# A change to a kernel

A Trainium2 kernel in raw Bass. Each change is traced through the code before it is run; then its result is given, and at the end why.

## The inputs

From the reference program:

~~~python
kernel_name = 'mk_decoder_preln_d2_seqx_r4_e1f229'
~~~

The reference program's inputs, by name, type and shape:

~~~text
x: float32 [8, 512, 256]
ctx_1024: float32 [8, 64, 256]
mask_Bx1xSxS2_bk1: bool [8, 1, 512, 64]
L0_attn_w_q: float32 [256, 1024]
L0_attn_w_k: float32 [256, 1024]
L0_attn_w_v: float32 [256, 1024]
L0_attn_w_proj: float32 [1024, 256]
L0_attn_b_proj: float32 [256]
L0_attn_ln_gamma: float32 [256]
L0_attn_ln_beta: float32 [256]
L0_xattn_Wq: float32 [256, 256]
L0_xattn_bq: float32 [256]
L0_xattn_Wk: float32 [256, 256]
L0_xattn_bk: float32 [256]
L0_xattn_Wv: float32 [256, 256]
L0_xattn_bv: float32 [256]
L0_ffn_W1: float32 [8, 1024, 256]
L0_ffn_b1: float32 [8, 1024]
L0_ffn_W2: float32 [8, 256, 1024]
L0_ffn_b2: float32 [8, 256]
L1_attn_gate_norm_w: float32 [256]
L1_attn_gate_in_norm_w: float32 [256]
L1_attn_gate_w: float32 [8, 256]
L1_attn_gp_norm_w: float32 [8, 256]
L1_attn_gp_w: float32 [8, 1024, 256]
L1_attn_dp_norm_w: float32 [8, 512]
L1_attn_dp_w: float32 [8, 256, 512]
L1_xattn_Wq: float32 [256, 256]
L1_xattn_bq: float32 [256]
L1_xattn_Wk: float32 [256, 256]
L1_xattn_bk: float32 [256]
L1_xattn_Wv: float32 [256, 256]
L1_xattn_bv: float32 [256]
L1_xattn_Wo: float32 [256, 256]
L1_xattn_bo: float32 [256]
L1_ffn_w1: float32 [1024, 256]
L1_ffn_b1: float32 [1024]
L1_ffn_w2: float32 [256, 1024]
L1_ffn_b2: float32 [256]
~~~

## The kernel

This version passes the check below. Parts that the changes do not touch are left out, as marked.

~~~python
from contextlib import ExitStack
import numpy as np
import concourse.bass as bass
from concourse import mybir
F32 = mybir.dt.float32
F16 = mybir.dt.float16
BF16 = mybir.dt.bfloat16
I32 = mybir.dt.int32
U32 = mybir.dt.uint32
U8 = mybir.dt.uint8
ALU = mybir.AluOpType
ACT = mybir.ActivationFunctionType
AX = mybir.AxisListType
# ... lines 14 to 16 left out
P = 128
B, S, D = 8, 512, 256
TT = S // P
NT = B * TT
DC = D // P
SK = 64
# ... lines 23 to 27 left out
        self.X = self.sb("X", [P, NT + TT, D], F32)
        self.ident = self.sb("ident", [P, P], F32)
        self.ident16 = self.sb("ident16", [P, P], BF16)
        self.ones_row = self.sb("ones_row", [1, P], F32)
        self.row_stats, self.mean_var = self.sb("row_stats", [P, NT, 6], F32), self.sb("mean_var", [P, NT, 2], F32)
        self.ps = ctx.enter_context(nc.psum_tensor("ps", [P, 8, 512], F32))
    def sb(self, name, shape, dt, ctx=None):
        return (ctx or self.ctx).enter_context(self.nc.sbuf_tensor(name, shape, dt))
    def sem(self, name, ctx=None):
        return (ctx or self.ctx).enter_context(self.nc.semaphore(name))
# ... lines 38 to 46 left out
    def __init__(self, core, ctx, tag, eps, tiles=TT):
        self.core, self.eps = core, eps
# ... lines 49 to 95 left out
        self.core, self.n = core, n
# ... lines 97 to 101 left out
    def turn(self, pe, column):
        nc, ident = self.core.nc, self.core.ident
        pe.wait_ge(self.ready, 1)
        pe.sem_inc(self.ready, -1)
        nc.tensor.transpose(self.columns, column, ident[:]).then_inc(self.turned, 1)
# ... lines 107 to 145 left out
def self_attention(core, x, w_q, w_k, w_v, w_proj, b_proj, gamma, beta):
    nc, X, ps, ident = core.nc, core.X, core.ps, core.ident
    H, HD = 16, 64
    HH = H * HD
    HC = HH // P
    KT = TT
    HALF = S // 2
    QB = S // HD
# ... lines 154 to 156 left out
    with ExitStack() as ctx:
        sb = lambda name, shape, dt=F32: core.sb(f"a_{name}", shape, dt, ctx)
        sem = lambda name: core.sem(f"a_{name}", ctx)
# ... lines 160 to 164 left out
        power, up, down = sb("power", [P, 3], I32), sb("up", [P, 3], I32), sb("down", [P, 3], I32)
# ... lines 166 to 179 left out
        top = sb("top", [P, 2, QB])
# ... lines 181 to 183 left out
        probs = sb("probs", [P, 2, KT, S])
# ... lines 185 to 190 left out
        w_loaded = [lasting(f"w_loaded{i}") for i in range(3)]
# ... lines 192 to 211 left out
        ROW, ST, AV, JOB = 0, 2, 5, 6
# ... lines 213 to 215 left out
        TURN = {(2 * c + 3) % H: c for c in range(HC)}
# ... lines 217 to 228 left out
        bank_of = {job: n % 2 for n, job in enumerate(in_order)}
        st_bank = lambda n: ST + (1 if n == H * KT - 1 else n % 3)
        st_free = {H * KT - 1: 2, 1: 2}
        with nc.Block() as block:
# ... lines 233 to 523 left out
            def _(dve):
# ... lines 525 to 565 left out
                def divide(h):
                    dve.wait_ge(av_full, 1)
                    dve.sem_inc(av_full, -1)
                    sums = ps[:, AV, 0:TT * (HD + 1)].rearrange("p (t d) -> p t d", d=HD + 1)
# ... lines 570 to 596 left out
                def batch(b, finish, more):
                    for h in range(H):
                        c = h // 2
                        before = (h - 1) % H
# ... lines 601 to 690 left out
                flat = lambda w, i: w[:, i].rearrange("p c n -> p (c n)")
# ... lines 692 to 724 left out
            def _(pool):
                each = lambda vec: vec[:].unsqueeze(1).broadcast_to([P, TT // 2, D])
                halves = (slice(0, TT // 2), slice(TT // 2, TT))
                def base(half):
# ... lines 729 to 733 left out
                    tiles = halves[half]
# ... lines 735 to 743 left out
                def diagonals(c, part):
# ... lines 745 to 748 left out
                    for i in range(2):
                        other = slice((1 - i) * HD, (2 - i) * HD)
                        made = nc.gpsimd.tensor_tensor(
# ... lines 752 to 807 left out
class LookAhead:
    def __init__(self, core, ctx, tag, bank):
        self.core, self.bank = core, bank
# ... lines 811 to 815 left out
        self.turned_out = core.sem(f"{tag}_turned_out", ctx)
    def rows(self, dve, b):
        ln, X = self.ln, self.core.X
# ... lines 819 to 825 left out
    def turn(self, pe):
        pe.wait_ge(self.rows_made, 1)
        pe.sem_inc(self.rows_made, -1)
        for c in range(DC):
            if c:
                pe.wait_ge(self.turned_out, 1)
                pe.sem_inc(self.turned_out, -1)
            self.turn_chunk(c)
        pe.wait_ge(self.turned_out, 1)
        pe.sem_inc(self.turned_out, -1)
    def turn_chunk(self, c, bank=None):
        nc, ps, bank = self.core.nc, self.core.ps, self.bank if bank is None else bank
# ... lines 838 to 844 left out
    def chunk_out(self, act, c, bank=None):
        act.wait_ge(self.turned, 1)
        act.sem_inc(self.turned, -1)
# ... lines 848 to 860 stand in the diff
        self.outbox = routes.outbox
# ... lines 862 to 882 stand in the diff
        nc.gpsimd.memset(self.all16[:], 1.0)
        nc.gpsimd.memset(self.upto[:], 1.0)
        pool.drain()
        nc.gpsimd.affine_select(out=self.upto[:], in_=self.upto[:], compare_op=ALU.is_ge, fill=0.0, base=0,
                                pattern=[[1, P]], channel_multiplier=-1)
        pool.drain().then_inc(self.made, 1)
    def numbers(self, dve):
        nc = self.core.nc
        nc.vector.memset(self.ones_col[:], 1.0)
        nc.vector.memset(self.carry[:], 0.0)
        dve.wait_ge(self.made, 1)
        dve.sem_inc(self.made, -1)
        nc.vector.tensor_copy(self.number[:], self.counting[:])
        for i in range(self.K):
            nc.vector.memset(self.share[:, i, NT:], 0.0)
            nc.vector.memset(self.slot[:, i, NT:], self.ROWS)
        dve.drain()
# ... lines 900 to 985 stand in the diff
                    in_=self.u[:, t, :], in_offset=None, bounds_check=self.ROWS - 1, oob_is_err=False).then_inc(self.sent, 16)
def middle(core, gate, context, w_q, b_q, w_k, b_k, w_v, b_v, w_1, b_1, w_2, b_2, gate_norm, gate_in_norm, gate_w):
    nc, X, ps, ident, ident16 = core.nc, core.X, core.ps, core.ident, core.ident16
# ... lines 989 to 991 left out
    FC = F // P
    BANKS, EARLY = 8, 6
# ... lines 994 to 1000 stand in the diff
        sbf = lambda name, shape, dt=F32: core.sb(f"f_{name}", shape, dt, ctx)
        sem = lambda name: core.sem(f"c_{name}", ctx)
        lasting = lambda name: core.sem(f"c_{name}")
        ln = LayerNorm(core, ctx, "c_ln", 1e-5, NT)
        shift = sb("shift", [P, NT])
# ... lines 1006 to 1015 left out
        top, sums, inv = sb("top", [P, TT]), sb("sums", [P, 2, TT]), sb("inv", [P, TT])
        probs = sb("probs", [P, TT, SK])
# ... lines 1018 to 1030 left out
        square, root_half, root_tmp, root = (sbg(n, [P, 4, TT]) for n in ("square", "root_half", "root_tmp", "root"))
# ... lines 1032 to 1039 left out
        ones = sbg("ones", [P, P])
# ... lines 1041 to 1044 left out
        up, minus_up = sbg("up", [P, 1]), sbg("minus_up", [P, 1])
        semg = lambda name: core.sem(f"gate_{name}", ctx)
        gate_loaded = core.sem("gate_loaded")
# ... lines 1048 to 1053 stand in the diff
        free = [sem(f"free{i}") for i in range(BANKS)]
        w_round, v_made = sem("w_round"), sem("v_made")
        pre_full, pre_out, v_full, cols_full, cols_out = (
            sem(n) for n in ("pre_full", "pre_out", "v_full", "cols_full", "cols_out"))
        normed, rows_made, rows_turned, rows_out = (sem(n) for n in ("normed", "rows_made", "rows_turned", "rows_out"))
        sc_full, less_top, exp_pe, exp_dve = (sem(n) for n in ("sc_full", "less_top", "exp_pe", "exp_dve"))
# ... lines 1060 to 1095 left out
        bank_of = {job: n % BANKS for n, job in enumerate(in_order)}
        with nc.Block() as block:
            @block.sync
            def _(sp):
# ... lines 1100 to 1111 left out
                for g in range(B):
                    if g >= 2:
                        sp.wait_ge(w_used, 1)
                        sp.sem_inc(w_used, -1)
                    sp.dma_start(w2[:, g % 2], w_2[g].rearrange("(c p) o -> p c o", p=P)).then_inc(w_loaded[g % 2], 16)
                    sp.dma_start(w1[:, g % 2, :, 0:D], w_1[g].rearrange("(c p) h -> p c h", p=P)).then_inc(w_loaded[g % 2], 16)
                    if g == 1:
# ... lines 1119 to 1124 left out
                        sp.dma_start(gate.outbox[gate.ROWS:gate.ROWS + 1, :], zeros[0:1, 0:D]).then_inc(gate.zeroed, 16)
                sp.wait_ge(w_used, 2)
                sp.sem_inc(w_used, -2)
# ... lines 1128 to 1131 left out
            def _(pool):
# ... lines 1133 to 1136 left out
                for b in range(B):
                    if b >= 2:
                        pool.wait_ge(b1_used, 1)
                        pool.sem_inc(b1_used, -1)
                    nc.gpsimd.tensor_copy(w1[:, b % 2, :, D:D + 1], b1_col[:, b * FC:(b + 1) * FC].unsqueeze(2)).then_inc(b1_set, 1)
# ... lines 1142 to 1148 stand in the diff
            @block.tensor
            def _(pe):
                def take(bank):
# ... lines 1152 to 1170 left out
                def scores(b, bank):
# ... lines 1172 to 1174 left out
                    for t in range(TT):
                        dst = ps[:, bank, t * SK:(t + 1) * SK]
# ... lines 1177 to 1212 left out
                def pair(g, m):
# ... lines 1214 to 1258 left out
                def gate_rows(b):
# ... lines 1260 to 1263 left out
                    for t in range(TT):
                        for c in range(DC):
                            at = (t * DC + c) * P
# ... lines 1267 to 1350 left out
                for b in range(B + GATE_STEPS):
# ... lines 1352 to 1365 left out
                    if 0 <= b - GATES < B:
                        gates(b - GATES)
                    if 1 <= b <= B:
                        for m in range(DC):
                            outputs(b - 1, m)
                    if b == CHOICE + 1:
# ... lines 1372 to 1378 stand in the diff
                        turn_back(b - 1, 0)
                        turn_back(b - 1, 1)
                    if b < B:
                        pair(b, 1)
# ... lines 1383 to 1392 left out
            def _(act):
                def early_out(dst, src, job, column=None):
                    act.wait_ge(pre_full, 1)
                    act.sem_inc(pre_full, -1)
                    if column is None:
                        nc.scalar.activation(dst, src, ACT.Copy).then_inc(free[early_bank[job]], 1)
                    else:
                        nc.scalar.activation(dst, src, ACT.Identity, bias=column).then_inc(free[early_bank[job]], 1)
# ... lines 1401 to 1424 left out
                def powers(b):
# ... lines 1426 to 1445 left out
                def pair_turned(g, m):
# ... lines 1447 to 1453 left out
                    if m:
                        act.sem_inc(w_used, 1)
                        act.sem_inc(b1_used, 1)
                def wT_turned(g):
# ... lines 1458 to 1460 left out
                    nc.scalar.activation(wT[:].rearrange("p c h -> p (c h)"), ps[:, bank, :], ACT.Copy).then_inc(free[bank], 1)
# ... lines 1462 to 1468 left out
                def experts_rows(b):
# ... lines 1470 to 1473 left out
                    act.drain().then_inc(u_made, 1)
                def square(b):
                    act.wait_ge(v_ready, 1)
                    act.sem_inc(v_ready, -1)
                    for t in range(TT):
                        nc.scalar.activation(g_junk[:, t * D:(t + 1) * D], g_v[:, t, :], ACT.Square, accum_out=squares[:, b % 2, t:t + 1])
                    act.drain().then_inc(squared, 1)
                def quantise(b):
# ... lines 1482 to 1484 left out
                    for t in range(TT):
                        nc.scalar.activation(a[:, t, :], a[:, t, :], ACT.Identity, scale=per[:, b % 2, t:t + 1], bias=up[:])
                    act.drain()
# ... lines 1488 to 1493 stand in the diff
                    act.sem_inc(r_turned, -1)
                    nc.scalar.activation(g_rT[:].rearrange("p t c q -> p (t c q)"), ps16(bank), ACT.Copy).then_inc(free[bank], 1)
                    act.drain().then_inc(r_out, 1)
# ... lines 1497 to 1503 left out
                nc.scalar.activation(b2_col[:], ps[:, cols, B * FC:B * (FC + DC)], ACT.Copy).then_inc(free[cols], 1)
# ... lines 1505 to 1521 left out
                for b in range(B + GATE_STEPS):
# ... lines 1523 to 1528 left out
                            f_rows_out(b - 1, c)
                    if b < B:
                        w2_out(b, 2)
# ... lines 1532 to 1537 stand in the diff
                        for m in range(DC):
                            outputs_out(b - 1, m)
                    if b < B:
                        pair_turned(b, 0)
                    if b > B and b - ROOTS < B:
# ... lines 1543 to 1549 stand in the diff
                    if b + 2 < B:
                        for c in range(DC):
# ... lines 1552 to 1564 left out
            def _(dve):
# ... lines 1566 to 1568 left out
                def less_maximum(bank):
                    dve.wait_ge(sc_full, 1)
                    dve.sem_inc(sc_full, -1)
                    rows = ps[:, bank, 0:TT * SK].rearrange("p (t k) -> p t k", k=SK)
                    nc.vector.tensor_reduce(top[:], rows, AX.X, ALU.max)
                    dve.drain()
                    nc.vector.tensor_tensor(probs[:], rows, top[:].unsqueeze(2).broadcast_to([P, TT, SK]),
                                            ALU.subtract).then_inc(free[bank], 1)
                    dve.drain().then_inc(less_top, 1)
# ... lines 1578 to 1591 left out
                def gate_values(b):
# ... lines 1593 to 1596 left out
                    for t in range(TT):
                        n = b * TT + t
# ... lines 1599 to 1604 stand in the diff
                def gate_roots(b):
                    j, seq = b % 2, slice(b * TT, (b + 1) * TT)
                    nc.vector.tensor_scalar(square[:, 0, :], mean_var[:, seq, 1], 1e-5, None, ALU.add)
                    dve.drain()
                    nc.vector.reciprocal(inverse[:], square[:, 0, :])
# ... lines 1610 to 1612 left out
                    nc.vector.tensor_scalar(square[:, 1, :], scale2[:], 1e-8, None, ALU.add)
# ... lines 1614 to 1731 left out
                for i in range(B // 2):
# ... lines 1733 to 1735 left out
                    nc.vector.tensor_tensor(v[:, 2 * i:2 * i + 2, :], ps[0:SK, bank, :].rearrange("p (j d) -> p j d", d=D),
                                            bv_row[0:SK, :].unsqueeze(1).broadcast_to([SK, 2, D]), ALU.add).then_inc(free[bank], 1)
# ... lines 1738 to 1743 left out
                for b in range(B + GATE_STEPS):
# ... lines 1745 to 1755 left out
                    if 0 <= b - GATES < B:
                        gate_logits(b - GATES)
                    if b == CHOICE:
                        gate.less_maximum(dve, 0)
                    if 0 <= b - ROOTS and b < B:
                        gate_roots(b - ROOTS)
                    if 0 <= b - VALUES < B:
# ... lines 1763 to 1768 stand in the diff
    nc.vector.tensor_scalar(peak, peak, 1e-5, None, ALU.max)
    dve.drain()
    nc.vector.reciprocal(per_step, peak)
# ... lines 1772 to 1775 left out
    for t in range(TT):
        part, factor = scale_tile(t)
        nc.vector.tensor_scalar(part, part, factor, ROUND, ALU.mult, ALU.add)
    dve.drain()
class Routes:
    def __init__(self, core, ctx):
        self.core = core
        self.K = 2
        self.ROWS = NT * P
        self.outbox = core.nc.dram_tensor("expert_out", (self.ROWS + 1, D), F32, kind="Internal").ap()
        self.slot = core.sb("m_slot", [P, self.K, NT + 2 * TT], U32, ctx)
        self.share = core.sb("m_share", [P, self.K, NT + 2 * TT], F32, ctx)
    def prepare(self, ctx):
        self.got = self.core.sb("b_got", [P, self.K, TT, D], F32, ctx)
        self.slot_now = self.core.sb("b_slot_now", [P, self.K, TT], U32, ctx)
        self.fetched = [[self.core.sem(f"b_fetched{i}{t}") for t in range(TT)] for i in range(self.K)]
        self.used = self.core.sem("b_used", ctx)
    def choose(self, pool, b, first=False):
        if not first:
            pool.wait_ge(self.used, self.K * TT)
            pool.sem_inc(self.used, -(self.K * TT))
        self.core.nc.gpsimd.tensor_copy(self.slot_now[:], self.slot[:, :, bass.ds(b * TT, TT)])
        pool.drain()
    def fetch(self, pool, choices):
        for i in choices:
            for t in range(TT):
                self.core.nc.gpsimd.indirect_dma_start(
                    out=self.got[:, i, t, :], out_offset=None, in_=self.outbox,
                    in_offset=bass.IndirectOffsetOnAxis(ap=self.slot_now[:, i, t:t + 1], axis=0),
                    bounds_check=self.ROWS, oob_is_err=False).then_inc(self.fetched[i][t], 16)
    def add(self, dve, b, choices=range(2)):
# ... lines 1807 to 1818 left out
def experts(core, routes, gate, up_norm, up_w, down_norm, down_w):
    nc, X, ps, ident, ident16 = core.nc, core.X, core.ps, core.ident, core.ident16
    E, I, K = 8, 512, 2
    ROOM = min(int(I * 1.5), NT * P // E)
    ROWS = E * ROOM
# ... lines 1824 to 1827 left out
    O = 2 * I
    OC, IC = O // P, I // P
    ps16 = lambda i: ps[:, i, :].bitcast(BF16)
    with ExitStack() as outer:
        upT = core.sb("m_upT", [P, E, DC, O], BF16, outer)
        downT = core.sb("m_downT", [P, E, IC, D], BF16, outer)
        w_mean = core.sb("m_w_mean", [P, E, 2], F32, outer)
        with ExitStack() as ctx:
            sb = lambda name, shape, dt=F32: core.sb(f"g_{name}", shape, dt, ctx)
# ... lines 1837 to 1874 stand in the diff
                            flat = w.rearrange("p c n -> p (c n)")
                            nc.scalar.activation(junk[:, 0:flat.shape[1]], flat, ACT.Abs, accum_out=w_sum[:, j, i:i + 1])
                            act.drain()
                        act.drain().then_inc(w_part, 1)
                    def turned_out(e):
                        for i in range(3):
# ... lines 1881 to 1962 stand in the diff
            sb = lambda name, shape, dt=F32: core.sb(f"e_{name}", shape, dt, ctx)
            sem = lambda name: core.sem(f"e_{name}", ctx)
            lasting = lambda name: core.sem(f"e_{name}")
            x_in = sb("x_in", [P, 2, RT, D])
            up_n, down_n = sb("up_n", [P, E, D]), sb("down_n", [P, E, I])
            junk = sb("junk", [P, 2 * I], BF16)
# ... lines 1969 to 1986 left out
            with nc.Block() as block:
                @block.sync
                def _(sp):
                    def load(e, j):
                        sp.dma_start(x_in[:, j], inbox[bass.ds(e * ROOM, ROOM), :].rearrange("(t p) d -> p t d", p=P)).then_inc(x_loaded[j], 16)
                    def store(e):
                        sp.wait_ge(c_made, RT)
                        sp.sem_inc(c_made, -RT)
                        sp.dma_start(outbox[bass.ds(e * ROOM, ROOM), :].rearrange("(t p) d -> p t d", p=P), c_out[:]).then_inc(c_stored, 16)
# ... lines 1996 to 2092 left out
                def _(pe):
                    def turn_rows():
                        pe.wait_ge(r_made, 1)
                        pe.sem_inc(r_made, -1)
                        for t in range(RT):
                            for c in range(DC):
                                at = (t * DC + c) * P
# ... lines 2100 to 2103 left out
                    def up(e, t):
# ... lines 2105 to 2111 left out
                    def turn_hidden():
                        pe.wait_ge(r2_made, 1)
                        pe.sem_inc(r2_made, -1)
                        for i in range(2):
                            for t in (2 * i, 2 * i + 1):
                                for c in range(IC):
                                    at = ((t % 2) * IC + c) * P
                                    last = nc.tensor.transpose(ps16(R2T + i)[:, at:at + P], r2[:, t, c * P:(c + 1) * P], ident16[:])
                            last.then_inc(r2_turned, 1)
                    def down(e):
# ... lines 2122 to 2153 left out
                def _(dve):
# ... lines 2155 to 2173 left out
                    def weigh(e, j, tiles):
# ... lines 2175 to 2178 left out
                        part = slice(tiles[0], tiles[-1] + 1)
# ... lines 2180 to 2219 left out
def masked_attention(core, routes, next_weights, context, mask, w_q, b_q, w_k, b_k, w_v, b_v, w_o, b_o):
    nc, X, ps, ident = core.nc, core.X, core.ps, core.ident
    H = 16
    HD = D // H
# ... lines 2224 to 2226 left out
    PC = H * SK // P
    with ExitStack() as ctx:
        sb = lambda name, shape, dt=F32: core.sb(f"x_{name}", shape, dt, ctx)
        sem = lambda name: core.sem(f"x_{name}", ctx)
# ... lines 2231 to 2246 left out
        top, inv = sb("top", [P, 2, H]), sb("inv", [P, PC, 2])
# ... lines 2248 to 2256 left out
        sc_full, sc_taken, top_made, less_top, powers = (sem(n) for n in ("sc_full", "sc_taken", "top_made", "less_top", "powers"))
        pT_full, pT_out, av_full, o_made = (sem(n) for n in ("pT_full", "pT_out", "av_full", "o_made"))
        oT_full, oT_out, out_full, out_done = (sem(n) for n in ("oT_full", "oT_out", "out_full", "out_done"))
        SC, PT, AV, OT, OUT, MISC = 0, 2, 4, 5, 6, 7
# ... lines 2261 to 2304 left out
                def less_maximum(t):
                    pool.wait_ge(top_made, 1)
                    pool.sem_inc(top_made, -1)
                    nc.gpsimd.tensor_tensor(s[:, t % 2], s[:, t % 2], top[:, t % 2].unsqueeze(2).broadcast_to([P, H, SK]),
                                            ALU.subtract).then_inc(less_top, 1)
# ... lines 2310 to 2459 left out
                def power(t):
                    act.wait_ge(less_top, 1)
                    act.sem_inc(less_top, -1)
                    flat = s[:, t % 2].rearrange("p h k -> p (h k)")
                    nc.scalar.activation(flat, flat, ACT.Exp).then_inc(powers, 1)
# ... lines 2465 to 2625 left out
def quantised_pair(core, weights, result):
    nc, X, ps, ident, ident16 = core.nc, core.X, core.ps, core.ident, core.ident16
    F, FC = weights.F, weights.FC
    EPS = 1e-8
    ps16 = lambda i: ps[:, i, :].bitcast(BF16)
    w1, w2, b1_rows, b2_rows = weights.w1, weights.w2, weights.b1_rows, weights.b2_rows
    loaded, LOADS = weights.loaded, weights.LOADS
    with ExitStack() as ctx:
        sb = lambda name, shape, dt=F32: core.sb(f"q_{name}", shape, dt, ctx)
        sem = lambda name: core.sem(f"q_{name}", ctx)
# ... lines 2636 to 2638 left out
        up, minus_up = sb("up", [P, 1]), sb("minus_up", [P, 1])
# ... lines 2640 to 2655 left out
        per_made, w1_whole, w2_whole, w_turned, w_out = (
            sem(n) for n in ("per_made", "w1_whole", "w2_whole", "w_turned", "w_out"))
        b_full, b_out, x_scaled = sem("b_full"), sem("b_out"), sem("x_scaled")
        turned, turned_out = sem("turned"), sem("turned_out")
# ... lines 2660 to 2666 left out
        ROWS, TURN, OUT, BACK = 4, 2, 4, 6
# ... lines 2668 to 3002 left out
        core = Core(nc, ctx)
# ... lines 3004 to 3032 left out
~~~

## The check

Each version is built for the chip and then run in the instruction-level simulator with its race detector on. The run must end, and the outputs must be finite and agree with the reference within bounds. A version can fail by a data race, a semaphore race, a deadlock, NaN or inf, wrong values, a read of memory that it has not written, or a refusal by the build. The simulator fills memory that was never written with NaN and refuses most reads of bytes that still belong to an earlier tile.

## Change 1, to the kernel above

~~~diff
--- before.py
+++ after.py
@@ -848,13 +848,15 @@
         self.core.nc.scalar.activation(self.xnT[:, c, :], self.core.ps[:, self.bank if bank is None else bank, :],
                                        ACT.Copy).then_inc(self.turned_out, 1)
 class GateRows:
-    E, K, HALVES = 8, 2, 2
-    HALF = NT // HALVES
+    E, K = 8, 2
+    SEQUENCES = (3, B - 3)
+    TILES = tuple(TT * n for n in SEQUENCES)
+    ROOM_T = max(TILES)
     def __init__(self, core, routes, ctx):
         self.core, self.slot, self.share = core, routes.slot, routes.share
         sb = lambda name, shape, dt=F32: core.sb(f"gate_{name}", shape, dt, ctx)
         sem = lambda name: core.sem(f"gate_{name}", ctx)
-        E, K, HALF = self.E, self.K, self.HALF
+        E, K, T = self.E, self.K, self.ROOM_T
         self.ROOM = min(int(512 * 1.5), NT * P // E)
         self.ROWS = E * self.ROOM
         assert K == routes.K and self.ROWS == routes.ROWS
@@ -862,21 +864,23 @@
         self.inbox = core.nc.dram_tensor("expert_in", (self.ROWS, D), F32, kind="Internal").ap()
         self.u = sb("u", [P, NT, D])
         self.logits = sb("logits", [P, NT, E])
-        self.probs, self.hot, self.place, self.before = (sb(n, [P, HALF, E]) for n in ("probs", "hot", "place", "before"))
-        self.kept = [sb(f"kept{i}", [P, HALF, E]) for i in range(K)]
-        self.kept16 = sb("kept16", [P, HALF, E], BF16)
-        self.best, self.best_at, self.best_no = sb("best", [P, HALF, 8]), sb("best_at", [P, HALF, 8], U32), sb("best_no", [P, HALF, 8])
-        self.top, self.sums, self.ones_col = (sb(n, [P, HALF]) for n in ("top", "sums", "ones_col"))
+        self.probs, self.hot, self.before = (sb(n, [P, T, E]) for n in ("probs", "hot", "before"))
+        self.place = self.probs
+        self.kept = [sb(f"kept{i}", [P, T, E]) for i in range(K)]
+        self.kept16 = sb("kept16", [P, T, E], BF16)
+        self.best, self.best_at, self.best_no = sb("best", [P, T, 8]), sb("best_at", [P, T, 8], U32), sb("best_no", [P, T, K])
+        self.top, self.sums, self.ones_col = (sb(n, [P, T]) for n in ("top", "sums", "ones_col"))
         self.counting, self.number, self.base = sb("counting", [P, E], I32), sb("number", [P, E]), sb("base", [P, E])
-        self.carry = sb("carry", [P, self.HALVES + 1, E])
+        self.carry = sb("carry", [P, len(self.TILES) + 1, E])
         self.upto, self.all16 = sb("upto", [P, P], BF16), sb("all16", [P, P], BF16)
         self.made, self.less_top, self.powers = sem("made"), sem("less_top"), sem("powers")
         self.kept_made, self.counts_full, self.slots_made = sem("kept_made"), sem("counts_full"), sem("slots_made")
         self.zeroed, self.sent = core.sem("gate_zeroed"), core.sem("gate_sent")
-        self.every = lambda x: x.unsqueeze(2).broadcast_to([P, HALF, E])
-        self.each = lambda x: x.unsqueeze(1).broadcast_to([P, HALF, E])
+        self.every = lambda x: x.unsqueeze(2).broadcast_to([P, x.shape[1], E])
+        self.each = lambda x, n: x.unsqueeze(1).broadcast_to([P, n, E])
     def tiles(self, h):
-        return slice(h * self.HALF, (h + 1) * self.HALF)
+        first = sum(self.TILES[:h])
+        return slice(first, first + self.TILES[h])
     def masks(self, pool):
         nc = self.core.nc
         nc.gpsimd.iota(self.counting[:], pattern=[[1, self.E]], base=0, channel_multiplier=0)
@@ -900,86 +904,90 @@
         nc.vector.tensor_scalar(self.base[:], self.number[:], float(self.ROOM), -float(self.ROWS), ALU.mult, ALU.add)
         dve.drain()
     def less_maximum(self, dve, h):
-        nc, logits = self.core.nc, self.logits[:, self.tiles(h), :]
+        nc, logits, top = self.core.nc, self.logits[:, self.tiles(h), :], self.top[:, 0:self.TILES[h]]
         dve.drain()
-        nc.vector.tensor_reduce(self.top[:], logits, AX.X, ALU.max)
+        nc.vector.tensor_reduce(top, logits, AX.X, ALU.max)
         dve.drain()
-        nc.vector.tensor_tensor(logits, logits, self.every(self.top[:]), ALU.subtract).then_inc(self.less_top, 1)
+        nc.vector.tensor_tensor(logits, logits, self.every(top), ALU.subtract).then_inc(self.less_top, 1)
     def power(self, act, h):
         act.wait_ge(self.less_top, 1)
         act.sem_inc(self.less_top, -1)
-        self.core.nc.scalar.activation(self.probs[:], self.logits[:, self.tiles(h), :], ACT.Exp).then_inc(self.powers, 1)
+        self.core.nc.scalar.activation(self.probs[:, 0:self.TILES[h], :], self.logits[:, self.tiles(h), :], ACT.Exp).then_inc(self.powers, 1)
     def choose(self, dve, h):
-        nc, probs, best, share = self.core.nc, self.probs, self.best, self.share
+        nc, share, n = self.core.nc, self.share, self.TILES[h]
+        probs, best, hot, sums, top = (x[:, 0:n] for x in (self.probs, self.best, self.hot, self.sums, self.top))
+        best_at, best_no = self.best_at[:, 0:n], self.best_no[:, 0:n]
         dve.wait_ge(self.powers, 1)
         dve.sem_inc(self.powers, -1)
-        nc.vector.tensor_reduce(self.sums[:], probs[:], AX.X, ALU.add)
+        nc.vector.tensor_reduce(sums, probs, AX.X, ALU.add)
         dve.drain()
-        nc.vector.reciprocal(self.sums[:], self.sums[:])
+        nc.vector.reciprocal(sums, sums)
         dve.drain()
-        nc.vector.tensor_tensor(probs[:], probs[:], self.every(self.sums[:]), ALU.mult)
+        nc.vector.tensor_tensor(probs, probs, self.every(sums), ALU.mult)
         dve.drain()
-        for t in range(self.HALF):
+        for t in range(n):
             nc.vector.max(best[:, t, :], probs[:, t, :])
         dve.drain()
-        for t in range(self.HALF):
-            nc.vector.max_index(self.best_at[:, t, :], best[:, t, :], probs[:, t, :])
+        for t in range(n):
+            nc.vector.max_index(best_at[:, t, :], best[:, t, :], probs[:, t, :])
         dve.drain()
-        nc.vector.tensor_copy(self.best_no[:], self.best_at[:])
+        nc.vector.tensor_copy(best_no, best_at[:, :, 0:self.K])
         for i in range(self.K):
             nc.vector.tensor_copy(share[:, i, self.tiles(h)], best[:, :, i])
         dve.drain()
         for i in range(self.K):
-            nc.vector.tensor_tensor(self.hot[:], self.each(self.number[:]), self.every(self.best_no[:, :, i]), ALU.is_equal)
-            nc.vector.tensor_scalar(self.top[:], best[:, :, i], 0.0, None, ALU.is_gt)
+            nc.vector.tensor_tensor(hot, self.each(self.number[:], n), self.every(best_no[:, :, i]), ALU.is_equal)
+            nc.vector.tensor_scalar(top, best[:, :, i], 0.0, None, ALU.is_gt)
             dve.drain()
-            nc.vector.tensor_tensor(self.kept[i][:], self.hot[:], self.every(self.top[:]), ALU.mult)
+            nc.vector.tensor_tensor(self.kept[i][:, 0:n], hot, self.every(top), ALU.mult)
             dve.drain()
-        nc.vector.tensor_tensor(self.kept16[:], self.kept[0][:], self.kept[1][:], ALU.add).then_inc(self.kept_made, 1)
-    def count(self, pe, bank):
-        nc, ps, N = self.core.nc, self.core.ps, self.HALF * self.E
-        kept = self.kept16[:].rearrange("p t e -> p (t e)")
+        nc.vector.tensor_tensor(self.kept16[:, 0:n], self.kept[0][:, 0:n], self.kept[1][:, 0:n], ALU.add).then_inc(self.kept_made, 1)
+    def count(self, pe, h, bank):
+        nc, ps, N = self.core.nc, self.core.ps, self.TILES[h] * self.E
+        kept = self.kept16[:, 0:self.TILES[h], :].rearrange("p t e -> p (t e)")
         nc.tensor.matmul(ps[:, bank, 0:N], self.upto[:], kept, start=True, stop=True)
         nc.tensor.matmul(ps[:, bank, N:2 * N], self.all16[:], kept, start=True, stop=True).then_inc(self.counts_full, 1)
     def slots(self, dve, h, bank, bank_free=None):
-        nc, ps, N, E, HALF = self.core.nc, self.core.ps, self.HALF * self.E, self.E, self.HALF
-        place, before, hot = self.place, self.before, self.hot
+        nc, ps, E, n = self.core.nc, self.core.ps, self.E, self.TILES[h]
+        N = n * E
+        place, before, hot, sums = (x[:, 0:n] for x in (self.place, self.before, self.hot, self.sums))
         dve.wait_ge(self.counts_full, 1)
         dve.sem_inc(self.counts_full, -1)
         upto_count = ps[:, bank, 0:N].rearrange("p (t e) -> p t e", e=E)
         tile_count = ps[:, bank, N:2 * N].rearrange("p (t e) -> p t e", e=E)
         for e in range(E):
-            nc.vector.tensor_tensor_scan(before[:, :, e], self.ones_col[:], tile_count[:, :, e], 0.0, ALU.mult, ALU.add)
+            nc.vector.tensor_tensor_scan(before[:, :, e], self.ones_col[:, 0:n], tile_count[:, :, e], 0.0, ALU.mult, ALU.add)
         dve.drain()
-        nc.vector.tensor_tensor(self.carry[:, h + 1, :], self.carry[:, h, :], before[:, HALF - 1, :], ALU.add)
+        nc.vector.tensor_tensor(self.carry[:, h + 1, :], self.carry[:, h, :], before[:, n - 1, :], ALU.add)
         dve.drain()
-        nc.vector.tensor_tensor(before[:], before[:], tile_count, ALU.subtract)
+        nc.vector.tensor_tensor(before, before, tile_count, ALU.subtract)
         dve.drain()
-        last = nc.vector.tensor_tensor(place[:], before[:], upto_count, ALU.add)
+        last = nc.vector.tensor_tensor(place, before, upto_count, ALU.add)
         if bank_free is not None:
             last.then_inc(bank_free, 1)
         dve.drain()
-        nc.vector.tensor_tensor(place[:], place[:], self.each(self.carry[:, h, :]), ALU.add)
+        nc.vector.tensor_tensor(place, place, self.each(self.carry[:, h, :], n), ALU.add)
         dve.drain()
-        nc.vector.tensor_scalar(hot[:], place[:], float(self.ROOM), None, ALU.is_le)
-        nc.vector.tensor_scalar(place[:], place[:], -1.0, None, ALU.add)
+        nc.vector.tensor_scalar(hot, place, float(self.ROOM), None, ALU.is_le)
+        nc.vector.tensor_scalar(place, place, -1.0, None, ALU.add)
         dve.drain()
-        nc.vector.tensor_tensor(place[:], place[:], self.each(self.base[:]), ALU.add)
+        nc.vector.tensor_tensor(place, place, self.each(self.base[:], n), ALU.add)
         dve.drain()
-        nc.vector.tensor_tensor(place[:], place[:], hot[:], ALU.mult)
+        nc.vector.tensor_tensor(place, place, hot, ALU.mult)
         dve.drain()
         for i in range(self.K):
-            nc.vector.tensor_tensor(self.kept[i][:], self.kept[i][:], place[:], ALU.mult)
+            nc.vector.tensor_tensor(self.kept[i][:, 0:n], self.kept[i][:, 0:n], place, ALU.mult)
             dve.drain()
-            nc.vector.tensor_reduce(self.sums[:], self.kept[i][:], AX.X, ALU.add)
+            nc.vector.tensor_reduce(sums, self.kept[i][:, 0:n], AX.X, ALU.add)
             dve.drain()
-            nc.vector.tensor_scalar(self.slot[:, i, self.tiles(h)], self.sums[:], float(self.ROWS), None, ALU.add)
+            nc.vector.tensor_scalar(self.slot[:, i, self.tiles(h)], sums, float(self.ROWS), None, ALU.add)
             dve.drain()
         dve.drain().then_inc(self.slots_made, 1)
     def send(self, pool, h):
         pool.wait_ge(self.slots_made, 1)
         pool.sem_inc(self.slots_made, -1)
-        for t in range(h * self.HALF, (h + 1) * self.HALF):
+        tiles = self.tiles(h)
+        for t in range(tiles.start, tiles.stop):
             for i in range(self.K):
                 self.core.nc.gpsimd.indirect_dma_start(
                     out=self.inbox, out_offset=bass.IndirectOffsetOnAxis(ap=self.slot[:, i, t:t + 1], axis=0),
@@ -994,7 +1002,7 @@
     E = gate.E
     VALUES, ROOTS, QUANTISE, GATES = 1, 2, 3, 4
     GATE_STEPS = GATES
-    CHOICE = B // gate.HALVES - 1 + GATES
+    CHOICE = gate.SEQUENCES[0] - 1 + GATES
     ps16 = lambda i: ps[:, i, :].bitcast(BF16)
     with ExitStack() as ctx:
         sb = lambda name, shape, dt=F32: core.sb(f"c_{name}", shape, dt, ctx)
@@ -1048,6 +1056,7 @@
         gw_part, gw_total, gw_round, gw_turned = (semg(n) for n in ("gw_part", "gw_total", "gw_round", "gw_turned"))
         v_ready, squared, per_made, u_made, zeros_made = (semg(n) for n in ("v_ready", "squared", "per_made", "u_made", "zeros_made"))
         r_made, r_turned, r_out, gates_full = (semg(n) for n in ("r_made", "r_turned", "r_out", "gates_full"))
+        a_used = semg("a_used")
         loaded, b_loaded = lasting("loaded"), lasting("b_loaded")
         w_loaded, w_used, b1_used = [sem("w_loaded0"), sem("w_loaded1")], sem("w_used"), sem("b1_used")
         over = AcrossMax(core, ctx, "c_over", 3, 6, 7)
@@ -1142,7 +1151,7 @@
                 pool.wait_ge(b1_used, 2)
                 pool.sem_inc(b1_used, -2)
                 pool.wait_ge(gate.zeroed, 16 * (E + 1))
-                pool.wait_ge(u_made, B // gate.HALVES)
+                pool.wait_ge(u_made, gate.SEQUENCES[0])
                 gate.send(pool, 0)
                 pool.wait_ge(u_made, B)
                 pool.sem_inc(u_made, -B)
@@ -1372,7 +1381,7 @@
                         pe.wait_ge(gate.kept_made, 1)
                         pe.sem_inc(gate.kept_made, -1)
                         take(bank_of["counts",])
-                        gate.count(pe, bank_of["counts",])
+                        gate.count(pe, 0, bank_of["counts",])
                     if b < B:
                         pair(b, 0)
                     if 1 <= b <= B:
@@ -1488,6 +1497,7 @@
                     nc.scalar.activation(g_r[:].rearrange("p t d -> p (t d)"), a.rearrange("p t d -> p (t d)"), ACT.Identity,
                                          bias=minus_up[:])
                     act.drain().then_inc(r_made, 1)
+                    act.drain().then_inc(a_used, 1)
                 def gate_rows_out(b):
                     bank = bank_of["gate_rows", b]
                     act.wait_ge(r_turned, 1)
@@ -1532,6 +1542,8 @@
                         w2_out(b, 3)
                     if b + 1 < B:
                         powers(b + 1)
+                    if b == B:
+                        square(b - ROOTS)
                     if b == 1:
                         act.wait_ge(gate.zeroed, 16 * (E + 1))
                     if 1 <= b <= B:
@@ -1543,7 +1555,7 @@
                         square(b - ROOTS)
                     if 0 <= b - QUANTISE < B:
                         quantise(b - QUANTISE)
-                    if 0 <= b - ROOTS and b <= B:
+                    if 0 <= b - ROOTS and b < B:
                         square(b - ROOTS)
                     if b < B:
                         pair_turned(b, 1)
@@ -1599,6 +1611,9 @@
                         nc.vector.scalar_tensor_tensor(out=g_v[:, t, :], in0=X[:, n, :], scalar=mean_var[:, n, 0:1], in1=norm1[:],
                                                        op0=ALU.subtract, op1=ALU.mult)
                     dve.drain().then_inc(v_ready, 1)
+                    if b >= 2:
+                        dve.wait_ge(a_used, 1)
+                        dve.sem_inc(a_used, -1)
                     nc.vector.tensor_tensor(g_a[:, b % 2], g_v[:], norm2[:].unsqueeze(1).broadcast_to([P, TT, D]), ALU.mult)
                     dve.drain()
                     nc.vector.tensor_reduce(g_peak[:, b % 2, :], g_a[:, b % 2], AX.X, ALU.max, apply_absolute_value=True)
@@ -1763,6 +1778,8 @@
                         gate_values(b - VALUES)
                     if b == CHOICE + 1:
                         gate.slots(dve, 0, bank_of["counts",], free[bank_of["counts",]])
+                dve.wait_ge(a_used, 2)
+                dve.sem_inc(a_used, -2)
 def quantise_rows(nc, dve, rows, peak, step, per_step, scale_tile):
     nc.vector.tensor_reduce(peak, rows, AX.X, ALU.max, apply_absolute_value=True)
     dve.drain()
@@ -1837,38 +1854,40 @@
             sem = lambda name: core.sem(f"g_{name}", ctx)
             lasting = lambda name: core.sem(f"g_{name}")
             junk = sb("junk", [P, OC * D], BF16)
+            BUFFERS = 4
+            AHEAD = BUFFERS - 1
             W_UP, W_ALL = OC * D, OC * D + DC * I
-            flat_a = sb("stage", [P, 2 * W_ALL + W_ALL // 2])
-            up = [flat_a[:, j * W_ALL:j * W_ALL + W_UP].rearrange("p (c h) -> p c h", h=D) for j in range(2)]
-            down = [flat_a[:, j * W_ALL + W_UP:(j + 1) * W_ALL].rearrange("p (c i) -> p c i", i=I) for j in range(2)]
-            below = flat_a[:, 2 * W_ALL:2 * W_ALL + W_ALL // 2].bitcast(BF16)
-            w3 = sb("w3", [P, W_ALL], BF16)
-            w_sum, half_w, minus_half_w = sb("w_sum", [P, 2, 2]), sb("half_w", [P, 2]), sb("minus_half_w", [P, 2])
+            stage = [sb(f"stage{j}", [P, W_ALL]) for j in range(BUFFERS)]
+            up = [w[:, 0:W_UP].rearrange("p (c h) -> p c h", h=D) for w in stage]
+            down = [w[:, W_UP:W_ALL].rearrange("p (c i) -> p c i", i=I) for w in stage]
+            below, w3 = sb("below", [P, W_ALL], BF16), sb("w3", [P, W_ALL], BF16)
+            w_sum, half_w, minus_half_w = sb("w_sum", [P, BUFFERS, 2]), sb("half_w", [P, 2]), sb("minus_half_w", [P, 2])
             ones = sb("ones", [P, P])
-            w_loaded, w_used = [sem("w_loaded0"), sem("w_loaded1")], sem("w_used")
+            w_loaded, w_used = [sem(f"w_loaded{j}") for j in range(BUFFERS)], sem("w_used")
             w_part, w_total, w_round, w_turned, w_out, w3_used = (
                 sem(n) for n in ("w_part", "w_total", "w_round", "w_turned", "w_out", "w3_used"))
-            HALF = gate.HALVES - 1
+            REST, COUNTS, TURNED = 1, 7, 4
             with nc.Block() as block:
                 @block.sync
                 def _(sp):
-                    with sp.Fori(0, E // 2) as pair:
-                        for j in range(2):
+                    for e in range(E):
+                        j = e % BUFFERS
+                        if e >= BUFFERS:
                             sp.wait_ge(w_used, 1)
                             sp.sem_inc(w_used, -1)
-                            e = pair * 2 + j
-                            sp.dma_start(up[j], up_w[e].rearrange("(c p) h -> p c h", p=P)).then_inc(w_loaded[j], 16)
-                            sp.dma_start(down[j], down_w[e].rearrange("(c p) i -> p c i", p=P)).then_inc(w_loaded[j], 16)
-                    sp.wait_ge(w_used, 2)
-                    sp.sem_inc(w_used, -2)
+                        sp.dma_start(up[j], up_w[e].rearrange("(c p) h -> p c h", p=P)).then_inc(w_loaded[j], 16)
+                        sp.dma_start(down[j], down_w[e].rearrange("(c p) i -> p c i", p=P)).then_inc(w_loaded[j], 16)
+                    sp.wait_ge(w_used, BUFFERS)
+                    sp.sem_inc(w_used, -BUFFERS)
                 @block.gpsimd
                 def _(pool):
-                    gate.send(pool, HALF)
+                    gate.send(pool, REST)
                     pool.wait_ge(gate.sent, 16 * K * NT)
                 @block.scalar
                 def _(act):
-                    gate.power(act, HALF)
-                    def magnitudes(j):
+                    gate.power(act, REST)
+                    def magnitudes(e):
+                        j = e % BUFFERS
                         act.wait_ge(w_loaded[j], 32)
                         act.sem_inc(w_loaded[j], -32)
                         for i, w in enumerate((up[j], down[j])):
@@ -1881,82 +1900,77 @@
                             act.wait_ge(w_turned, 1)
                             act.sem_inc(w_turned, -1)
                             dst = upT[:, e, i, :] if i < DC else downT[:, e].rearrange("p c n -> p (c n)")
-                            nc.scalar.activation(dst, ps16(4 + i), ACT.Copy).then_inc(w_out, 1)
-                    magnitudes(0)
-                    with act.Fori(0, E // 2 - 1) as pair:
-                        for j in range(2):
-                            magnitudes((j + 1) % 2)
-                            turned_out(pair * 2 + j)
-                    magnitudes(1)
-                    turned_out(E - 2)
-                    turned_out(E - 1)
+                            nc.scalar.activation(dst, ps16(TURNED + i), ACT.Copy).then_inc(w_out, 1)
+                    for e in range(AHEAD):
+                        magnitudes(e)
+                    for e in range(E):
+                        if e + AHEAD < E:
+                            magnitudes(e + AHEAD)
+                        turned_out(e)
                 @block.tensor
                 def _(pe):
-                    pe.wait_ge(gate.kept_made, 1)
-                    pe.sem_inc(gate.kept_made, -1)
-                    gate.count(pe, 2)
-                    def total(j):
+                    def total(e):
                         pe.wait_ge(w_part, 1)
                         pe.sem_inc(w_part, -1)
-                        nc.tensor.matmul(ps[:, j, 0:2], ones[:], w_sum[:, j, :], start=True, stop=True).then_inc(w_total, 1)
-                    def turn():
+                        nc.tensor.matmul(ps[:, e % BUFFERS, 0:2], ones[:], w_sum[:, e % BUFFERS, :], start=True, stop=True).then_inc(w_total, 1)
+                    def turn(e):
                         pe.wait_ge(w_round, 1)
                         pe.sem_inc(w_round, -1)
-                        pe.wait_ge(w_out, 3)
-                        pe.sem_inc(w_out, -3)
+                        if e:
+                            pe.wait_ge(w_out, 3)
+                            pe.sem_inc(w_out, -3)
                         for m in range(DC):
                             for c in range(OC):
-                                last = nc.tensor.transpose(ps16(4 + m)[:, c * P:(c + 1) * P],
+                                last = nc.tensor.transpose(ps16(TURNED + m)[:, c * P:(c + 1) * P],
                                                            w3[:, c * D + m * P:c * D + (m + 1) * P], ident16[:])
                             last.then_inc(w_turned, 1)
                         for c in range(IC):
                             for m in range(DC):
                                 at = OC * D + m * I + c * P
-                                last = nc.tensor.transpose(ps16(6)[:, c * D + m * P:c * D + (m + 1) * P], w3[:, at:at + P], ident16[:])
+                                last = nc.tensor.transpose(ps16(TURNED + DC)[:, c * D + m * P:c * D + (m + 1) * P], w3[:, at:at + P], ident16[:])
                         last.then_inc(w_turned, 1)
                         pe.drain().then_inc(w3_used, 1)
-                    total(0)
-                    pe.sem_inc(w_out, 3)
-                    pe.sem_inc(w3_used, 1)
-                    with pe.Fori(0, E // 2 - 1) as pair:
-                        for j in range(2):
-                            total((j + 1) % 2)
-                            turn()
-                    total(1)
-                    turn()
-                    turn()
+                    pe.wait_ge(gate.kept_made, 1)
+                    pe.sem_inc(gate.kept_made, -1)
+                    gate.count(pe, REST, COUNTS)
+                    for e in range(AHEAD):
+                        total(e)
+                    for e in range(E):
+                        if e + AHEAD < E:
+                            total(e + AHEAD)
+                        turn(e)
                     pe.wait_ge(w_out, 3)
                     pe.sem_inc(w_out, -3)
                 @block.vector
                 def _(dve):
                     nc.vector.memset(ones[:], 1.0)
-                    dve.sem_inc(w_used, 2)
-                    gate.less_maximum(dve, HALF)
-                    gate.choose(dve, HALF)
-                    gate.slots(dve, HALF, 2)
-                    with dve.Fori(0, E // 2) as pair:
-                        for j in range(2):
-                            dve.wait_ge(w_total, 1)
-                            dve.sem_inc(w_total, -1)
-                            mean = w_mean[:, bass.ds(pair * 2 + j, 1), :].rearrange("p e i -> p (e i)")
-                            for i, n in enumerate((O * D, D * I)):
-                                nc.vector.tensor_scalar(mean[:, i:i + 1], ps[:, j, i:i + 1], 1.0 / n, 1e-5, ALU.mult, ALU.max)
-                            dve.drain()
-                            nc.vector.tensor_scalar(half_w[:], mean, 0.5, None, ALU.mult)
-                            nc.vector.tensor_scalar(minus_half_w[:], mean, -0.5, None, ALU.mult)
-                            dve.drain()
-                            parts = ((0, up[j], slice(0, W_UP)), (1, down[j], slice(W_UP, W_ALL)))
-                            flat = lambda w: w.rearrange("p c n -> p (c n)")
-                            for i, w, part in parts:
-                                nc.vector.tensor_scalar(below[:, part], flat(w), minus_half_w[:, i:i + 1], None, ALU.is_lt)
-                            dve.drain()
+                    gate.less_maximum(dve, REST)
+                    gate.choose(dve, REST)
+                    gate.slots(dve, REST, COUNTS)
+                    for e in range(E):
+                        j = e % BUFFERS
+                        dve.wait_ge(w_total, 1)
+                        dve.sem_inc(w_total, -1)
+                        mean = w_mean[:, e, :]
+                        for i, n in enumerate((O * D, D * I)):
+                            nc.vector.tensor_scalar(mean[:, i:i + 1], ps[:, j, i:i + 1], 1.0 / n, 1e-5, ALU.mult, ALU.max)
+                        dve.drain()
+                        nc.vector.tensor_scalar(half_w[:], mean, 0.5, None, ALU.mult)
+                        nc.vector.tensor_scalar(minus_half_w[:], mean, -0.5, None, ALU.mult)
+                        dve.drain()
+                        parts = ((0, up[j], slice(0, W_UP)), (1, down[j], slice(W_UP, W_ALL)))
+                        flat = lambda w: w.rearrange("p c n -> p (c n)")
+                        for i, w, part in parts:
+                            nc.vector.tensor_scalar(below[:, part], flat(w), minus_half_w[:, i:i + 1], None, ALU.is_lt)
+                        dve.drain()
+                        if e:
                             dve.wait_ge(w3_used, 1)
                             dve.sem_inc(w3_used, -1)
-                            for i, w, part in parts:
-                                nc.vector.scalar_tensor_tensor(out=w3[:, part], in0=flat(w), scalar=half_w[:, i:i + 1], in1=below[:, part],
-                                                               op0=ALU.is_gt, op1=ALU.subtract)
-                            dve.drain().then_inc(w_round, 1)
-                            dve.drain().then_inc(w_used, 1)
+                        for i, w, part in parts:
+                            nc.vector.scalar_tensor_tensor(out=w3[:, part], in0=flat(w), scalar=half_w[:, i:i + 1], in1=below[:, part],
+                                                           op0=ALU.is_gt, op1=ALU.subtract)
+                        dve.drain().then_inc(w_round, 1)
+                        dve.drain().then_inc(w_used, 1)
                     dve.wait_ge(w3_used, 1)
                     dve.sem_inc(w3_used, -1)
         with ExitStack() as ctx:
~~~

### Trace

1. The diff, in order.
 - GateRows: two equal halves become `SEQUENCES = (3, B - 3)`, so `TILES` = (12, 20) and `ROOM_T` = 20. `place` becomes an alias of `probs`, `best_no` shrinks to K columns, and `each`/`every` take lengths.
 - `less_maximum`, `power`, `choose`, `count` and `slots` use `0:n` prefixes, `send` the range of `tiles(h)`; `count` gains `h`.
 - middle: `CHOICE` goes from 7 to 6, the pool waits `u_made` ≥ 3, and a new semaphore `a_used` appears (ACT increments, DVE waits). `square(6)` moves earlier in ACT's step 8.
 - experts: weight staging goes from 2 to 4 buffers, loops are unrolled, `below` gets its own buffer, counts use bank 7, totals use banks 0..3, and the priming increments disappear.

2. Class constants. The generator over `SEQUENCES` takes its outer iterable in class scope, and TT and B are globals, so it builds. `tiles(0)` = 0:12 and `tiles(1)` = 12:32, covering NT = 32. `carry` has 3 rows, of which 0, 1 and 2 are used.

3. Does the alias `place = probs` lose live data? In `choose`, `probs` is last read by `max_index`, followed by a drain; later lines read `best`, `best_no` and `kept`. `slots` first writes `place` after `counts_full`, which follows `kept_made`. The next writer, `power(act, 1)`, is in the following Block, after DVE's `less_maximum(1)`. No overlap.

4. Are new reads written first? `best_no` [P,n,2] is copied from `best_at[:, :, 0:K]` and only columns 0 and 1 are read. `ones_col` is memset over all 20 columns. `kept16[:, 0:n]` is written whole before `count`, whose rearranged prefix is contiguous. For h=1, N = 160 and 2N = 320 fp32 columns, within the 512 of a bank. The second `start=True` clears has_written bits of the bank, not data, and the first product is complete; the Trainium skill's PSUM page states exactly that. Each DVE instruction in `slots` still has at most one PSUM input.

5. Timing of CHOICE. At DVE step 6, `gate_logits(2)` precedes `gate.less_maximum(dve, 0)`, so tiles 0..11 exist. PE counts at step 7, after `gates(3)` and `outputs(6, m)` and before `pair(7, 0)`. The calls of `choose(0)` and `power(0)` and the list `in_order` are left out, so their agreement with the new step cannot be read. On printed lines, DVE's `slots(0)` ends step 7 and frees the bank. Could PE want that bank back first? `slots(0)` sits behind `gate_values(6)`, which waits for `quantise(4)` on ACT, behind `pair_turned(7, 0)`. That needs the bank of `pair(7, 0)`, one of eight. No cycle is shown.

6. The moved `square`. In steps b<8, ACT runs `quantise(b-3)` then `square(b-2)`. In step 8 `square(6)` now precedes `quantise(5)`. What depended on the old order? `gate_values(7)` writes `g_a[:, 1]`, which `quantise(5)` reads and rewrites; the old path was `squared(6)` after `quantise(5)`. The new lines `dve.wait_ge(a_used, 1)` under `b >= 2` make `gate_values(7)` wait for the sixth increment, that of `quantise(5)`: waits for b=2..7 match quantise 0..5. The increment is on a drain after both activations, so it signals completion.
 `square(6)` waits `v_ready` from DVE step 7, and writes `squares[:, 0]`, last used for sequence 4 by `gate_roots(4)` in DVE step 6, earlier than that `v_ready`. `per[:, 1]` for `quantise(5)` is next written by `gate_roots(7)`, which needs `square(7)` in ACT step 9. Ordered.

7. Does `a_used` deadlock? `v_ready` is incremented before the wait. At step s DVE waits for `quantise(s-3)`, in ACT step s, which needs `per_made` from DVE step s-1. For s<8, `gate_roots(s-2)` already waited for `squared(s-2)`, later than that quantise on ACT, so nothing is added. At s=8 the quantise stands behind `outputs_out(7, m)`, which waits on PE; the DVE work PE needs there comes before `gate_values(7)`. Count: 8 increments, 6 taken in the loop and 2 at the end, leaving 0. One engine increments in order, so a value of 2 does not let a wait pass too early.

8. `u_made`: ACT increments per sequence; ≥ 3 covers `u` tiles 0..11 sent by half 0. The later `wait_ge(u_made, B)` and −8 remain. `send(1)` covers tiles 12..31 in the experts block; the total of 64 DMAs still meets `16 * K * NT`.

9. Staging loads. SP fills 0..3 freely; e=4..7 each take one `w_used`. DVE increments it after its drain for that expert, and ACT read the buffer before `w_part`, so stage[0] is rewritten only after expert 0. Eight increments, 4 taken in the loop and 4 at the end. Each `w_loaded[j]` reaches 32 and is taken by ACT before the next loads of j can begin.

10. Totals. PE's `total(4)` writes bank 0, read by DVE for expert 0. It needs `w_part` of expert 4, hence its load, hence `w_used` of expert 0, after the DVE read. `w_sum[:, 0]` follows the same chain. Banks 0..3, 4..6 and 7 never overlap, so DVE in `slots` and PE transposes do not collide.

11. Removed priming. `w3_used`: 8 increments, DVE takes 7 (`if e`) plus 1 at the end. `w_out`: 24, PE takes 7·3 + 3. `w_round`, `w_total` and `w_part` are 8 each way. First trip: ACT parts 0..2, PE count then totals 0..2; then ACT part 3, PE `total(3)`, `turn(0)` after `w_round`; ACT `turned_out(0)`. Middle trip e=1: ACT `magnitudes(4)` needs DVE's expert 0 only, which needs no later ACT work. At e=5 no look-ahead remains. No cycle. `ones` is memset by DVE before `kept_made`, which PE still takes before any total.

12. Space. W_ALL = 3072. Staging and `below` grow from 30720 to 55296 bytes. Visible in that scope: X and constants 39168, routes 640, upT/downT/w_mean 49216, gate about 39700, g_ buffers about 66100; near 194800 of about 212800. About 18000 remain for unseen buffers. In middle the gate adds about 144 bytes net; its total cannot be formed. Three more semaphores are added, and their count is also unseen.

13. Weighing: no printed line shows a fault. The riskiest new access is `gate_values(7)` overwriting `g_a[:, 1]` while `quantise(5)` may still run; `dve.wait_ge(a_used, 1)` closes it. What remains is the unseen bank order for the earlier count, and space. The forecast is a pass.

Verdict before the run: it passes the check (chance of passing: 79 in 100).

### Result

The version passed the check. It also gave the right result on a Trainium2 chip.

## Why change 1 passed

A near version failed with a data race:

~~~text
RaceCondition: Single-core race (core 0)
WRITE(gate_a) without proper synchronization with prior op READ(gate_a) which is Activation instruction #1673, but this WRITE is only synchronized with Activation instructions through #1668.
Prior Instruction I-24242 : ACT Activation out=[dt.bfloat16@gate_r_set:[[1024, 128], [1, 1024]]] in=[dt.float32@gate_a_set+1024:[[2048, 128], [1, 1024]], dt.float32@gate_minus_up_set:[[1, 128], [1, 1]], 1, 0] func=ActivationFunctionType.Identity 
[cut]
~~~

From that version to this one:

~~~diff
--- before.py
+++ after.py
@@ -1057,4 +1057,5 @@
         v_ready, squared, per_made, u_made, zeros_made = (semg(n) for n in ("v_ready", "squared", "per_made", "u_made", "zeros_made"))
         r_made, r_turned, r_out, gates_full = (semg(n) for n in ("r_made", "r_turned", "r_out", "gates_full"))
+        a_used = semg("a_used")
         loaded, b_loaded = lasting("loaded"), lasting("b_loaded")
         w_loaded, w_used, b1_used = [sem("w_loaded0"), sem("w_loaded1")], sem("w_used"), sem("b1_used")
@@ -1497,4 +1498,5 @@
                                          bias=minus_up[:])
                     act.drain().then_inc(r_made, 1)
+                    act.drain().then_inc(a_used, 1)
                 def gate_rows_out(b):
                     bank = bank_of["gate_rows", b]
@@ -1610,4 +1612,7 @@
                                                        op0=ALU.subtract, op1=ALU.mult)
                     dve.drain().then_inc(v_ready, 1)
+                    if b >= 2:
+                        dve.wait_ge(a_used, 1)
+                        dve.sem_inc(a_used, -1)
                     nc.vector.tensor_tensor(g_a[:, b % 2], g_v[:], norm2[:].unsqueeze(1).broadcast_to([P, TT, D]), ALU.mult)
                     dve.drain()
@@ -1774,4 +1779,6 @@
                     if b == CHOICE + 1:
                         gate.slots(dve, 0, bank_of["counts",], free[bank_of["counts",]])
+                dve.wait_ge(a_used, 2)
+                dve.sem_inc(a_used, -2)
 def quantise_rows(nc, dve, rows, peak, step, per_step, scale_tile):
     nc.vector.tensor_reduce(peak, rows, AX.X, ALU.max, apply_absolute_value=True)
~~~

The place most likely to break is `g_a[:, b % 2]`. The change moves `square(6)` ahead of `quantise(5)` in ACT's step 8. Before, `squared(6)` came after `quantise(5)`, so DVE's wait for it also covered the reads of `g_a[:, 1]`. The exact place of that wait is in left-out lines. After the move it covers only earlier ACT work, and `gate_values(7)` writes the same half.

`dve.wait_ge(a_used, 1)` under `if b >= 2` replaces the lost order. The waits for b = 2..7 pair with `quantise` 0..5. Each increment sits on `act.drain()` after the last read. Eight increments are matched by six single waits and the final wait of 2.

The near version lacks just these lines. Its message names a write to `gate_a` not properly synchronised with a prior read by Activation #1673, with the write ordered only through #1668. The read starts at `gate_a_set+1024`, the odd half, writes `gate_r_set` and takes `gate_minus_up_set`: the second activation of `quantise`. The pair is likely `quantise(5)` and `gate_values(7)`; no sequence number is printed.

The rule, from the code and the message: within a Block, a buffer that another engine reads may be rewritten only after a wait that follows its last read. The Trainium skill says engines run in parallel and synchronise only through semaphores. This version also gave the right result on the chip.

The trace in hindsight. The forecast was right. Step 6 decided it: it named the path lost with `square(6)` and the `a_used` wait that replaces it, the lines whose absence made the near version race. The space sum in step 12 recounts to 194816 bytes, with about 18000 left of about 212800. Steps 6 and 7 rest on left-out lines for the `squared` wait inside `gate_roots` and for where `gate_roots(6)` is called. Step 5 rests on the unseen calls of `choose(0)` and `power(0)` and the unseen `in_order`; step 12 on unseen buffers and the semaphore count. The pass settles those doubts for this version.

To carry over. When an instruction that signals another engine is moved earlier in its queue, list every buffer whose reuse was ordered by that signal only because of its old place, and find the new wait for each.
